# A change to a kernel

A Trainium2 kernel in raw Bass. Each change is traced through the code before it is run; then its result is given, and at the end why.

## The inputs

From the reference program:

~~~python
kernel_name = 'mk_adaln_d1_jaxref_r2_370ba4'
~~~

The reference program's inputs, by name, type and shape:

~~~text
L0_attn_x: float32 [8, 2048, 512]
L0_attn_time_decay: float32 [512]
L0_attn_time_first: float32 [512]
L0_attn_Wk: float32 [512, 512]
L0_attn_Wv: float32 [512, 512]
L0_attn_Wr: float32 [512, 512]
L0_attn_Wo: float32 [512, 512]
L0_attn_ln_gamma: float32 [512]
L0_attn_ln_beta: float32 [512]
L0_ffn_router_w0: float32 [512, 32]
L0_ffn_wg0: float32 [32, 512, 256]
L0_ffn_wu0: float32 [32, 512, 256]
L0_ffn_wd0: float32 [32, 256, 512]
L0_ffn_router_w1: float32 [512, 32]
L0_ffn_wg1: float32 [32, 512, 256]
L0_ffn_wu1: float32 [32, 512, 256]
L0_ffn_wd1: float32 [32, 256, 512]
L0_c: float32 [8, 512]
L0_wmod: float32 [512, 3072]
~~~

## The kernel

This version passes the check below. Parts that the changes do not touch are left out, as marked.

~~~python
from contextlib import ExitStack
import concourse.bass as bass
import concourse.mybir as mybir
P = 128
F32 = mybir.dt.float32
F32R = mybir.dt.float32r
BF16 = mybir.dt.bfloat16
U32 = mybir.dt.uint32
ALU = mybir.AluOpType
ACT = mybir.ActivationFunctionType
AX_X = mybir.AxisListType.X
EPS = 1e-5
# ... lines 13 to 16 left out
CA1, SA, CB1, SB, GA, GBH = range(6)
# ... lines 18 to 28 left out
    for sem, value in waits:
# ... lines 30 to 66 left out
def build(nc, x, vec, wkvr, wo, rw, wex, cT, wmod, out):
    B, T, C = x.shape
# ... lines 69 to 77 left out
    TILES = 2 * N // P + E
    SLOTS = G * TILES
    COLS = -(-SLOTS // P)
    assert SPB == 4 and KC == 4 and C == BANK and TILES % 8 == 0 and N % P == 0 and E == B * 4
    assert GROUPS * SPB % NBANK == 0 and SPLITS == 6 * 6 and WROW == 6 * 512
    xf = x.rearrange("b t c -> (b t) c")
    mod_d = nc.dram_tensor("mod_d", (B, 6 * C), F32, kind="Internal").ap()
    h2g_d = nc.dram_tensor("h2g_d", (N + 2 * P, 2 * C), F32, kind="Internal").ap()
    list_d = nc.dram_tensor("list_d", ((ROWS + 1) * P, 2), F32, kind="Internal").ap()
    wsp_d = nc.dram_tensor("wsp_d", (GE * P, 2 * WROW), F32, kind="Internal").ap()
    with ExitStack() as whole:
        ident = whole.enter_context(nc.sbuf_tensor("ident", [P, P], F32))
        ps = whole.enter_context(nc.psum_tensor("ps", [P, NBANK, BANK], F32))
        base = whole.enter_context(nc.sbuf_tensor("base", [P, GE], F32))
        first_entry = whole.enter_context(nc.sbuf_tensor("first_entry", [P, GE], F32))
        slot = whole.enter_context(nc.sbuf_tensor("slot", [P, COLS], U32))
        sidx = whole.enter_context(nc.sbuf_tensor("sidx", [P, 2, TJ * G * 2], U32))
        pairs = whole.enter_context(nc.sbuf_tensor("pairs", [P, 2, TJ * G * 2, 2], F32))
        with nc.cleanup_on_exit():
            stage_a(nc, locals())
        stage_c(nc, locals())
def stage_a(nc, L):
    B, KC, GE, E, G, C = L["B"], L["KC"], L["GE"], L["E"], L["G"], L["C"]
    N, wex, out = L["N"], L["wex"], L["out"]
    ps, ident, base, first_entry = L["ps"], L["ident"], L["base"], L["first_entry"]
    sidx, pairs = L["sidx"], L["pairs"]
    xf, mod_d, h2g_d, list_d, wsp_d = L["xf"], L["mod_d"], L["h2g_d"], L["list_d"], L["wsp_d"]
    ROWS = L["ROWS"]
    R = TJ * G
    with ExitStack() as ctx:
        def sb(name, shape, dt=F32):
            return ctx.enter_context(nc.sbuf_tensor(name, shape, dt))
        def sem(name):
            return nc.alloc_semaphore(name)
        xin = sb("xin", [P, 4, TJ, C])
        hb = sb("hb", [P, TJ, C])
        h2T = sb("h2T", [P, KC, TT])
        xTh = sb("xTh", [P, KC, TT], F32R)
        xTl = sb("xTl", [P, KC, TT], F32R)
        wTh = sb("wTh", [P, 3, KC, C], F32R)
        wTl = sb("wTl", [P, 3, KC, C], F32R)
        woh = sb("woh", [P, KC, C], F32R)
        wol = sb("wol", [P, KC, C], F32R)
        pw = sb("pw", [P, KC, TT])
        gs = sb("gs", [P, KC, 4])
        cs = sb("cs", [P, 2, TT + 1])
        cr = sb("cr", [P, KC])
        sg = sb("sg", [P, 2, TT])
        aa = sb("aa", [P, 2, TT])
        sTh = sb("sTh", [P, KC, TT], F32R)
        sTl = sb("sTl", [P, KC, TT], F32R)
        h2 = sb("h2", [P, TJ, C])
        sraw = sb("sraw", [P, 4, C])
        shigh = sb("shigh", [P, 4, C], F32R)
        rws = sb("rws", [P, KC, GE])
        lgt = sb("lgt", [P, R, E])
        m8 = sb("m8", [P, R, 8])
        i8 = sb("i8", [P, R, 8], U32)
        ixf = sb("ixf", [P, R, 2])
        nm = sb("nm", [P, R])
        d2 = sb("d2", [P, R])
        e2 = sb("e2", [P, R])
        den = sb("den", [P, R])
        hit = sb("hit", [P, 2, R, E])
        hits = sb("hits", [P, TJ, GE], BF16)
        qq = sb("qq", [P, TJ, GE])
        slf = sb("slf", [P, 2, R])
        mod = sb("mod", [P, 5, C])
        iota = sb("iota", [P, E])
        ones = sb("ones", [P, 1])
        tri = sb("tri", [P, P], BF16)
        oneb = sb("oneb", [P, P], BF16)
        bias = sb("bias", [P, 3, KC])
        tdc = sb("tdc", [P, KC])
        tfc = sb("tfc", [P, KC])
        gmc = sb("gmc", [P, KC])
        btc = sb("btc", [P, KC])
        half = sb("half", [P, TJ])
        stf, mvf, vaf, rsf = sb("stf", [P, TJ, 6]), sb("mvf", [P, TJ, 3]), sb("vaf", [P, TJ]), sb("rsf", [P, TJ])
        nmg = sb("nmg", [P, TJ])
# ... lines 158 to 168 stand in the diff
        proj_done = sem("proj_done")
        backT_done = sem("backT_done")
        logit_done = sem("logit_done")
        frontT_done = sem("frontT_done")
        out_done = sem("out_done")
        rank_done = sem("rank_done")
        k_biased = sem("k_biased")
        r_sig = sem("r_sig")
        s_hi = sem("s_hi")
        h2T_copied = sem("h2T_copied")
        lg_copied = sem("lg_copied")
        x_hi = sem("x_hi")
        stg_hi = sem("stg_hi")
        exped = sem("exped")
        z_ready = sem("z_ready")
        s_ready, s_split = sem("s_ready"), sem("s_split")
        f_rstd, g_rstd, b_rstd = sem("f_rstd"), sem("g_rstd"), sem("b_rstd")
        f_stats, f_aggr, f_var = sem("f_stats"), sem("f_aggr"), sem("f_var")
        h_half, h_ready = sem("h_half"), sem("h_ready")
        g_stats, g_aggr, g_var = sem("g_stats"), sem("g_aggr"), sem("g_var")
        g_nm = sem("g_nm")
        x_split = sem("x_split")
        kv_ready, carry, wk_ready, scan = sem("kv_ready"), sem("carry"), sem("wk_ready"), sem("scan")
        carried = sem("carried")
        wkv_ready = sem("wkv_ready")
        x1_ready = sem("x1_ready")
        b_stats, b_aggr, b_var = sem("b_stats"), sem("b_aggr"), sem("b_var")
        h2_half, h2_ready = sem("h2_half"), sem("h2_ready")
        top_max, top_idx = sem("top_max"), sem("top_idx")
        top_kept, idx_f, hit_ready, hits_ready = sem("top_kept"), sem("idx_f"), sem("hit_ready"), sem("hits_ready")
        rank_read, base_moved, at_hit, at_sum = sem("rank_read"), sem("base_moved"), sem("at_hit"), sem("at_sum")
        slot_ready, id_ready, w_ready = sem("slot_ready"), sem("id_ready"), sem("w_ready")
        wo_scaled = sem("wo_scaled")
        low_pool, low_dve = sem("low_pool"), sem("low_dve")
        def low_of(j):
            return low_dve if j % PER_STEP in DVE_LOW else low_pool
        def bank(s, q):
            return ps[:, (s * GROUPS + q) % NBANK, :]
        def worked(n, q):
            if n < 0:
                return n == -1 and FRONTT <= q < FRONTT + KC
            behind = 2 if q == RANK else 1 if OUTP <= q < RANK or BACKT <= q < BACKT + KC or q == LOGIT else 0
            return n - behind >= 0 and n - behind < 4 * B
        def bank_free(pe, b, s, q):
            at = s * GROUPS + q - NBANK
            while isinstance(b, int) and at > -GROUPS and not worked(4 * b + at // GROUPS, at % GROUPS):
                at -= NBANK
            s0, q0 = at // GROUPS, at % GROUPS
            if q0 == LOGIT:
                who, m, v, s0 = lg_copied, 1, 1, s0 - 1
            elif BACKT <= q0 < BACKT + KC:
                who, m, v, s0 = h2T_copied, 4, q0 - BACKT + 1, s0 - 1
            elif q0 >= FRONTT:
                who, m, v, s0 = x_split, 4, q0 - FRONTT + 1, s0 + 1
            elif q0 == RANK:
                who, m, v, s0 = base_moved, 1, 1, s0 - 2
            elif OUTP <= q0 < RANK:
                who, m, v, s0 = x1_ready, 4, q0 - OUTP + 1, s0 - 1
            else:
                dc = next(i for i in range(KC) if q0 in PROJ[i])
                who, m, v = (scan, wkv_ready, r_sig)[PROJ[dc].index(q0)], 4, dc + 1
            wait(pe, who, cnt(b, s0, m, v))
        block = ctx.enter_context(nc.Block())
        @block.sync
        def _(sp):
            def load_x(b, s):
                row = (b * (4 * TT) + s * TT) if s < 4 else ((b + 1) % B) * (4 * TT) + (s - 4) * TT
                gate(sp, (x1_out, cnt(b, s - 4, 16, 16)), (h2_half, cnt(b, s - 4, 4, 4)))
                sp.dma_start(xin[:, s % 4], xf[bass.ds(row, TT), :].rearrange("(j p) c -> p j c", p=P)
                             ).then_inc(x_in[s % 4], 16)
            def store_x1(b, s):
                wait(sp, x1_ready, cnt(b, s, 4, 4))
                row = b * (4 * TT) + s * TT
                sp.dma_start(out[bass.ds(row, TT), :].rearrange("(j p) c -> p j c", p=P), xin[:, s % 4]
                             ).then_inc(x1_out, 16)
            def store_h2(b, s):
                gate(sp, (h2_ready, cnt(b, s, 4, 4)))
                row = b * (4 * TT) + s * TT
                sp.dma_start(h2g_d[bass.ds(row, TT), 0:C].rearrange("(j p) c -> p j c", p=P), h2[:]
                             ).then_inc(h2_out, 16)
            def spread_gate(b, part):
                sp.dma_start(h2g_d[bass.ds(b * (4 * TT) + part * P, P), C:2 * C],
                             mod_d[bass.ds(b, 1), GBH * C:(GBH + 1) * C].to_broadcast([P, C])
                             ).then_inc(gb_out, 16)
            def load_mod(b, first, n, sem_):
                sp.dma_start(mod[:, first:first + n, :].rearrange("p r c -> p (r c)"),
                             mod_d[bass.ds(b, 1), first * C:(first + n) * C].to_broadcast([P, n * C])
                             ).then_inc(sem_, 16)
            def split_at(b, j):
                e, part = split_no(j) // 6, split_no(j) % 6
                if e < 4:
                    return wex[0], bass.ds(b * (4 * P) + e * P, P), bass.ds(b * (4 * P) + e * P, P), part
                return wex[1], bass.ds(b * (2 * P) + (e - 4) * P, P), bass.ds(b * (2 * P) + (E + e - 4) * P, P), part
            def stage_out(b, j):
                wait(sp, low_of(j), lows(b, j))
                if j not in WO_PART:
                    _, _, rows, part = split_at(b, j)
                    for col, tile in zip(PARTS[part], (shigh[:, j % 4].bitcast(F32), sraw[:, j % 4])):
                        sp.dma_start(wsp_d[rows, col:col + C], tile).then_inc(stg_out[j % 4], 16)
            def stage_in(b, j):
                at = b
                if j >= JOBS:
                    b, j, at = b + 1, j - JOBS, (b + 1) % B
                gate(sp, (low_of(j - 4), lows(b, j - 4)), (stg_out[j % 4], jout(b, j - 4)))
                if j in WO_PART:
                    k = WO_PART[j]
                    sp.dma_start(sraw[:, j % 4], L["wo"][k * P:(k + 1) * P, :]).then_inc(stg_in[j % 4], 16)
                else:
                    src, rows, _, part = split_at(at, j)
                    sp.dma_start(sraw[:, j % 4], src[rows, part * C:(part + 1) * C]).then_inc(stg_in[j % 4], 16)
            def step(b, s, first):
                def turn(i):
                    j = s * PER_STEP + i
                    if i % 2 == 0 and i < 8:
                        spread_gate(b, s * 4 + i // 2)
                    if not (first and j == 0):
                        stage_out(b - 1 if j == 0 else b, (j - 1) % JOBS)
                    stage_in(b, j + 2)
                turn(0)
                load_x(b, s + 2)
                turn(1)
                turn(2)
                if s == 2:
                    gate(sp, (wo_scaled, 4 * b + 4), (h_ready, cnt(b, 3, 4, 4)))
                    load_mod((b + 1) % B, CA1, 2, modf_in)
                    load_mod((b + 1) % B, GA, 1, ga_in)
                turn(3)
                turn(4)
                if not (first and s == 0):
                    store_x1(b, s - 1)
                    store_h2(b, s - 1)
                if s == 0 and not first:
                    wait(sp, h2_ready, cnt(b, -1, 4, 4))
                    load_mod(b, CB1, 2, modb_in)
                for i in range(5, PER_STEP):
# ... lines 304 to 311 stand in the diff
                step(0, s, True)
            with sp.Fori(1, B) as b:
                for s in range(4):
                    step(b, s, False)
            store_x1(B, -1)
            store_h2(B, -1)
            stage_out(B - 1, JOBS - 1)
            sp.wait_ge(x1_out, 16 * 4 * B)
            sp.wait_ge(h2_out, 16 * 4 * B)
            sp.wait_ge(gb_out, 16 * 16 * B)
            for i in range(4):
                sp.wait_ge(stg_out[i], 32 * SPLITS // 4 * B)
            for par in range(2):
                sp.wait_ge(x_in[par], 16 * (B + 1))
                sp.wait_ge(x_in[2 + par], 16 * B)
            sp.wait_ge(modf_in, 16 * (B + 1))
            sp.wait_ge(ga_in, 16 * (B + 1))
            for i in range(4):
                sp.wait_ge(stg_in[i], 16 * (JOBS // 4 * B + (i < 2)))
        @block.tensor
        def _(pe):
            def split3(o, lh, ll, rh, rl, first, last):
                nc.tensor.matmul(o, lh, rh, start=first, stop=False)
                nc.tensor.matmul(o, lh, rl, start=False, stop=False)
                return nc.tensor.matmul(o, ll, rh, start=False, stop=last)
            def project(b, s, dc, parts=(0, 1, 2)):
                d = slice(dc * P, (dc + 1) * P)
                for w in parts:
                    q = PROJ[dc][w]
                    bank_free(pe, b, s, q)
                    for k in range(KC):
                        if dc == 0 and w == 0:
                            pe.wait_ge(x_split, cnt(b, s, 4, k + 1))
                        last = split3(bank(s, q), wTh[:, w, k, d], wTl[:, w, k, d],
                                      xTh[:, k, :], xTl[:, k, :], k == 0, k == KC - 1)
                    last.then_inc(proj_done, 1)
            def back(b, s):
                pe.wait_ge(h2_ready, cnt(b, s - 1, 4, 4))
                for k in range(KC):
                    bank_free(pe, b, s, BACKT + k)
                    for j in range(TJ):
                        last = nc.tensor.transpose(bank(s, BACKT + k)[:, j * P:(j + 1) * P],
                                                   h2[:, j, k * P:(k + 1) * P], ident[:])
                    last.then_inc(backT_done, 1)
            def logits(b, s):
                bank_free(pe, b, s, LOGIT)
                pe.wait_ge(h2T_copied, cnt(b, s - 1, 4, 4))
                for j in range(TJ):
                    for k in range(KC):
                        last = nc.tensor.matmul(bank(s, LOGIT)[:, j * GE:(j + 1) * GE],
                                                h2T[:, k, j * P:(j + 1) * P], rws[:, k, :],
                                                start=(k == 0), stop=(k == KC - 1))
                last.then_inc(logit_done, 1)
            def front(b, s):
                pe.wait_ge(z_ready, cnt(b, s + 1, 4, 4))
                for k in range(KC):
                    bank_free(pe, b, s, FRONTT + k)
                    for j in range(TJ):
                        last = nc.tensor.transpose(bank(s, FRONTT + k)[:, j * P:(j + 1) * P],
                                                   hb[:, j, k * P:(k + 1) * P], ident[:])
                    last.then_inc(frontT_done, 1)
            def output(b, s):
                pe.wait_ge(s_split, cnt(b, s - 1, 4, 4))
                if s == 1:
                    pe.wait_ge(low_of(3), lows(b, 3))
                    pe.wait_ge(low_of(5), lows(b, 5))
                for j in range(TJ):
                    t = slice(j * P, (j + 1) * P)
                    bank_free(pe, b, s, OUTP + j)
                    for k in range(KC):
                        last = split3(bank(s, OUTP + j), sTh[:, k, t], sTl[:, k, t],
                                      woh[:, k, :], wol[:, k, :], k == 0, k == KC - 1)
                    last.then_inc(out_done, 1)
            def ranks(b, s):
                bank_free(pe, b, s, RANK)
                pe.wait_ge(hits_ready, cnt(b, s - 2, 1, 1))
                o = bank(s, RANK)
                for j in range(TJ):
                    for i in range(j):
                        nc.tensor.matmul(o[:, j * GE:(j + 1) * GE], oneb[:], hits[:, i, :], start=(i == 0), stop=False)
# ... lines 392 to 422 left out
        def _(act):
# ... lines 424 to 439 left out
            def stage_hi(b, j):
# ... lines 441 to 445 left out
                else:
                    dst = shigh[:, j % 4]
                nc.scalar.copy(dst, sraw[:, j % 4]).then_inc(stg_hi, 1)
# ... lines 449 to 456 left out
            def turned(b, s):
                for k in range(KC):
                    act.wait_ge(backT_done, cnt(b, s - 1, 4, k + 1))
                    wait(act, logit_done, cnt(b, s - 2, 1, 1))
                    if k == 0 and isinstance(b, int) and b == 0 and s == 1:
                        act.wait_ge(listed, 32)
# ... lines 463 to 478 left out
            def step(b, s, first):
# ... lines 480 to 496 left out
                if back_too:
                    turned(b, s)
# ... lines 499 to 520 left out
            turned(B, 0)
# ... lines 522 to 524 left out
        def _(pool):
# ... lines 526 to 534 left out
            def scale_wo(b, j):
                if WO_PART[j] == 0:
                    pool.wait_ge(ga_in, (b + 1) * 16 if isinstance(b, int) else b * 16 + 16)
                pool.wait_ge(stg_in[j % 4], jin(b, j))
                nc.gpsimd.tensor_tensor(sraw[:, j % 4], sraw[:, j % 4], mod[:, GA, :], ALU.mult).then_inc(wo_scaled, 1)
            def stage_lo(b, j):
# ... lines 541 to 543 left out
                else:
                    dst, high = sraw[:, j % 4].bitcast(F32R), shigh[:, j % 4]
                nc.gpsimd.tensor_tensor(dst, sraw[:, j % 4], high.bitcast(F32), ALU.subtract).then_inc(low_pool, 1)
# ... lines 547 to 554 left out
            def scatter(b, s, first, last):
                if first == 0:
                    if isinstance(b, int) and b == 0 and s == 0:
                        pool.wait_ge(listed, 32)
# ... lines 559 to 611 left out
        def _(dve):
            V = nc.vector
            def norm_front(b, s, part):
                u = s % 4
                if part == 0:
                    dve.wait_ge(x_in[u], 16 * (b + s // 4 + 1) if isinstance(b, int) else b * 16 + (s // 4 + 1) * 16)
# ... lines 618 to 627 left out
                elif part == 1:
                    if s % 4 == 0:
                        row = b + s // 4
                        dve.wait_ge(modf_in, 16 * (row + 1) if isinstance(b, int) else b * 16 + (s // 4 + 1) * 16)
                    wait(dve, frontT_done, cnt(b, s - 1, 4, 4))
                    for j in range(TJ):
                        V.scalar_tensor_tensor(out=hb[:, j, :], in0=xin[:, u, j, :], scalar=mvf[:, j, 0:1],
                                               in1=mod[:, CA1, :], op0=ALU.subtract, op1=ALU.mult).then_inc(h_half, 1)
                elif part == 2:
                    dve.wait_ge(f_rstd, cnt(b, s, 1, 1))
                    for j in range(TJ):
                        dve.wait_ge(h_half, cnt(b, s, 4, j + 1))
                        V.scalar_tensor_tensor(out=hb[:, j, :], in0=hb[:, j, :], scalar=rsf[:, j:j + 1],
                                               in1=mod[:, SA, :], op0=ALU.mult, op1=ALU.add).then_inc(h_ready, 1)
# ... lines 642 to 662 left out
            def chunk(b, s, dc):
# ... lines 664 to 679 left out
                V.tensor_tensor_scan(cs[:, dc % 2, 1:TT + 1], ones[:, 0:1].to_broadcast([P, TT]), wk,
# ... lines 681 to 700 left out
            def modulate(b, s):
                if s == 0:
                    dve.wait_ge(modb_in, (b + 1) * 16 if isinstance(b, int) else b * 16 + 16)
                wait(dve, h2_out, cnt(b, s - 1, 16, 16))
                wait(dve, backT_done, cnt(b, s - 1, 4, 4))
                for j in range(TJ):
                    V.scalar_tensor_tensor(out=h2[:, j, :], in0=xin[:, s % 4, j, :], scalar=mvb[:, j, 0:1],
                                           in1=mod[:, CB1, :], op0=ALU.subtract, op1=ALU.mult).then_inc(h2_half, 1)
                dve.wait_ge(b_rstd, cnt(b, s, 1, 1))
                for j in range(TJ):
                    dve.wait_ge(h2_half, cnt(b, s, 4, j + 1))
                    V.scalar_tensor_tensor(out=h2[:, j, :], in0=h2[:, j, :], scalar=rsb[:, j:j + 1],
                                           in1=mod[:, SB, :], op0=ALU.mult, op1=ALU.add).then_inc(h2_ready, 1)
            def stage_lo(b, j):
                dve.wait_ge(stg_hi, jn(b, j, 1, 1))
                if j in WO_PART:
                    dst, high = wol[:, WO_PART[j], :], woh[:, WO_PART[j], :]
                else:
                    dst, high = sraw[:, j % 4].bitcast(F32R), shigh[:, j % 4]
                V.tensor_tensor(dst, sraw[:, j % 4], high.bitcast(F32), ALU.subtract).then_inc(low_dve, 1)
            def topk(b, s):
                for r in range(R):
                    if r == 0:
                        gate(dve, (lg_copied, cnt(b, s, 1, 1)),
                             (top_idx, cnt(b, s - 1, 8, 8)), (top_kept, cnt(b, s - 1, 2, 2)))
                    V.max(m8[:, r, :], lgt[:, r, :]).then_inc(top_max, 1)
                for r in range(R):
                    gate(dve, (top_max, cnt(b, s, 8, r + 1)), (idx_f, cnt(b, s - 1, 1, 1)))
                    V.max_index(i8[:, r, :], m8[:, r, :], lgt[:, r, :]).then_inc(top_idx, 1)
                wait(dve, exped, cnt(b, s - 1, 9, 9))
                V.tensor_scalar(nm[:], m8[:, :, 0], -1.0, None, ALU.mult).then_inc(top_kept, 1)
                V.tensor_tensor(d2[:], m8[:, :, 1], m8[:, :, 0], ALU.subtract).then_inc(top_kept, 1)
                dve.wait_ge(top_idx, cnt(b, s, 8, 8))
                wait(dve, hit_ready, cnt(b, s - 1, 1, 1))
                V.tensor_copy(ixf[:], i8[:, :, 0:2]).then_inc(idx_f, 1)
                dve.wait_ge(idx_f, cnt(b, s, 1, 1))
                wait(dve, at_sum, cnt(b, s - 1, 1, 1))
                if isinstance(b, int) and b == 0 and s == 0:
                    dve.wait_ge(zeroed, 96)
                V.tensor_tensor(hit[:], iota[:].unsqueeze(1).unsqueeze(1).to_broadcast([P, 2, R, E]),
                                ixf[:].rearrange("p r k -> p k r").unsqueeze(3).to_broadcast([P, 2, R, E]),
                                ALU.is_equal).then_inc(hit_ready, 1)
                dve.wait_ge(hit_ready, cnt(b, s, 1, 1))
                wait(dve, rank_done, cnt(b, s - 1, 1, 1))
                V.tensor_tensor(hits[:].rearrange("p j e -> p (j e)"), hit[:, 0].rearrange("p r e -> p (r e)"),
                                hit[:, 1].rearrange("p r e -> p (r e)"), ALU.add).then_inc(hits_ready, 1)
            def place(b, s):
                u = s % 2
                o = bank(s + 2, RANK)
                dve.wait_ge(rank_done, cnt(b, s, 1, 1))
                wait(dve, base_moved, cnt(b, s - 1, 1, 1))
                wait(dve, at_hit, cnt(b, s - 1, 1, 1))
                V.tensor_tensor(qq[:], o[:, 0:TJ * GE].rearrange("p (j e) -> p j e", j=TJ),
                                base[:].unsqueeze(1).to_broadcast([P, TJ, GE]), ALU.add).then_inc(rank_read, 1)
                dve.wait_ge(rank_read, cnt(b, s, 1, 1))
                V.tensor_tensor(base[:], o[:, TJ * GE:(TJ + 1) * GE], base[:], ALU.add).then_inc(base_moved, 1)
                dve.wait_ge(base_moved, cnt(b, s, 1, 1))
                V.tensor_tensor(hit[:].rearrange("p k r e -> p k (r e)"), hit[:].rearrange("p k r e -> p k (r e)"),
                                qq[:].rearrange("p j e -> p (j e)").unsqueeze(1).to_broadcast([P, 2, R * E]),
                                ALU.mult).then_inc(at_hit, 1)
                dve.wait_ge(at_hit, cnt(b, s, 1, 1))
                wait(dve, slot_ready, cnt(b, s - 1, 1, 1))
                V.tensor_reduce(slf[:], hit[:], AX_X, ALU.add).then_inc(at_sum, 1)
                dve.wait_ge(exped, cnt(b, s, 9, 9))
                wait(dve, scattered[u], dcnt(b, s - 2, 16))
                wv = pairs[:, u, :, 1].rearrange("p (r k) -> p r k", k=2)
                V.reciprocal(wv[:, :, 0], den[:]).then_inc(w_ready, 1)
                dve.wait_ge(w_ready, cnt(b, s, 2, 1))
                V.tensor_tensor(wv[:, :, 1], e2[:], wv[:, :, 0], ALU.mult).then_inc(w_ready, 1)
                V.tensor_scalar(pairs[:, u, :, 0], pairs[:, u, :, 0], 2.0 * TT, None, ALU.add).then_inc(id_ready, 1)
                dve.wait_ge(at_sum, cnt(b, s, 1, 1))
                V.tensor_copy(sidx[:, u, :].rearrange("p (r k) -> p k r", k=2), slf[:]).then_inc(slot_ready, 1)
            def step(b, s, first):
                norm_front(b, s + 1, 1)
                if not (first and s < 2):
                    topk(b, s - 2)
                chunk(b, s, 0)
                norm_front(b, s + 1, 2)
                if not (first and s == 0):
                    residual(b, s - 1)
                norm_front(b, s + 1, 3)
                if not (first and s < 2):
                    place(b, s - 2)
                if not (first and s == 0):
                    modulate(b, s - 1)
                stage_lo(b, s * PER_STEP + 4)
                chunk(b, s, 1)
                stage_lo(b, s * PER_STEP + 5)
                chunk(b, s, 2)
                stage_lo(b, s * PER_STEP + 6)
                norm_front(b, s + 2, 0)
                chunk(b, s, 3)
                split_x(b, s)
            for part in range(4):
                norm_front(0, 0, part)
            split_x(0, -1)
            norm_front(0, 1, 0)
            for s in range(4):
                step(0, s, True)
            with dve.Fori(1, B) as b:
                for s in range(4):
                    step(b, s, False)
            topk(B, -2)
            place(B, -2)
            residual(B, -1)
            modulate(B, -1)
            topk(B, -1)
            place(B, -1)
def setup(nc, L, A):
    B, KC, C, E, GE = L["B"], L["KC"], L["C"], L["E"], L["GE"]
# ... lines 811 to 820 stand in the diff
    wm = [hb[:], sraw[:], shigh[:].bitcast(F32)]
    cin = aa[:, 0, 0:KC * B].rearrange("p (k b) -> p k b", k=KC)
    csig = aa[:, 1, 0:KC * B].rearrange("p (k b) -> p k b", k=KC)
    csil = sg[:, 0, 0:KC * B].rearrange("p (k b) -> p k b", k=KC)
    tdn = sg[:, 0, KC * B:KC * B + KC]
    mrow = [mod[0:B, i, :] for i in range(5)] + [cs[0:B, 0, 0:C]]
    ORDER = (SA, CA1, GA, SB, CB1, GBH)
    with ExitStack() as ctx:
        def sem(name):
            return nc.alloc_semaphore(name)
        small_in, rw_in = sem("s_small_in"), sem("s_rw_in")
        raw_in = [sem(f"s_raw_in{i}") for i in range(3)]
        wm_in = [sem(f"s_wm_in{i}") for i in range(3)]
# ... lines 834 to 840 stand in the diff
            sp.dma_start(aa[:, 0, 0:KC * B], L["cT"]).then_inc(small_in, 16)
            for i, t in enumerate((tdc, tfc, gmc, btc)):
                sp.dma_start(t[:], L["vec"][i]).then_inc(small_in, 16)
            def load_wm(i):
                if i >= 3:
                    sp.wait_ge(modded, i - 2)
                sp.dma_start(wm[i % 3], L["wmod"][:, i * C:(i + 1) * C].rearrange("(k p) d -> p k d", p=P)
                             ).then_inc(wm_in[i % 3], 16)
            load_wm(0)
            load_wm(1)
            for w in range(3):
                sp.dma_start(raw[w], L["wkvr"][w].rearrange("(k p) d -> p k d", p=P)).then_inc(raw_in[w], 16)
            for s in range(2):
                sp.dma_start(xin[:, s], xf[s * TT:(s + 1) * TT, :].rearrange("(j p) c -> p j c", p=P)).then_inc(x_in[s], 16)
            for i in range(2, 6):
                load_wm(i)
# ... lines 857 to 863 stand in the diff
            g = nc.gpsimd
            g.memset(ident[:], 0.0).then_inc(filled, 1)
            g.memset(tri[:], 1.0).then_inc(filled, 1)
            g.memset(oneb[:], 1.0)
            g.memset(ones[:], 1.0)
            g.memset(half[:], -0.5)
            for t in (A["mvf"], A["mvg"], A["mvb"]):
                g.memset(t[:, :, 2:3], EPS)
            g.memset(hit[:], 0.0).then_inc(made, 1)
            pattern = h2T[:].rearrange("p k t -> p (k t)").rearrange("p (a n c) -> p a n c", a=8, c=2)
            g.memset(pattern[:, :, :, 1], 0.0)
            pool.wait_ge(made, 1)
            g.iota(pattern[:, :, :, 0], [[0, 8], [1, P]], base=L["N"], channel_multiplier=0,
                   allow_small_or_imprecise_dtypes=True).then_inc(made, 1)
            ids = pairs[:].rearrange("p u (j k) c -> p u j k c", j=TJ)[:, :, :, :, 0]
            for u in range(2):
                g.iota(ids[:, u], [[P, TJ], [0, 4]], base=(u - 2) * TT, channel_multiplier=1,
                       allow_small_or_imprecise_dtypes=True)
            for t in (L["base"], L["first_entry"]):
                g.iota(t[:], [[L["N"], GE]], base=0, channel_multiplier=0, allow_small_or_imprecise_dtypes=True)
            g.iota(L["slot"][:], [[P, L["COLS"]]], base=0, channel_multiplier=1)
            g.iota(iota[:], [[1, E]], base=0, channel_multiplier=0, allow_small_or_imprecise_dtypes=True)
            pool.wait_ge(filled, 2)
            g.affine_select(out=ident[:], in_=ident[:], compare_op=ALU.not_equal, fill=1.0, base=0,
                            pattern=[[-1, P]], channel_multiplier=1)
            g.affine_select(out=tri[:], in_=tri[:], compare_op=ALU.is_gt, fill=0.0, base=0,
                            pattern=[[1, P]], channel_multiplier=-1)
        @block.scalar
        def _(act):
            act.wait_ge(small_in, 80)
            nc.scalar.activation(tdc[:], tdc[:], ACT.Sigmoid).then_inc(sig, 1)
            nc.scalar.activation(tfc[:], tfc[:], ACT.Sigmoid).then_inc(sig, 1)
            nc.scalar.activation(csig, cin, ACT.Sigmoid).then_inc(sig, 1)
            for w in range(3):
                act.wait_ge(raw_in[w], 16)
                for k in range(KC):
                    nc.scalar.activation(wTh[:, w, k, :], raw[w][:, k, :], ACT.Copy, scale=gmc[:, k:k + 1]).then_inc(hi, 1)
            act.wait_ge(made, 2)
            zero = hit[:].rearrange("p k r e -> p (k r e)")
            for at in (N, N + P):
                for half_ in range(2):
                    act.dma_start(h2g_d[at:at + P, half_ * C:(half_ + 1) * C], zero).then_inc(zeroed, 16)
                act.dma_start(out[at:at + P, :], zero).then_inc(zeroed, 16)
            pattern = h2T[:].rearrange("p k t -> p (k t)")
            act.dma_start(list_d[ROWS * P:(ROWS + 1) * P, :].rearrange("n c -> (n c)").unsqueeze(0),
                          pattern[0:1, 0:2 * P]).then_inc(listed, 16)
            rows = list_d[0:ROWS * P, :].rearrange("(p a n) c -> p a (n c)", p=P, n=8 * P)
            act.dma_start(rows, pattern.unsqueeze(1).to_broadcast([P, ROWS // (8 * P), 8 * P * 2])).then_inc(listed, 16)
        @block.tensor
        def _(pe):
            def row(i):
                pe.wait_ge(wm_in[i % 3], 16 * (i // 3 + 1))
                for k in range(KC):
                    last = nc.tensor.matmul(ps[0:B, i, :], csil[:, k, :], wm[i % 3][:, k, :],
                                            start=(k == 0), stop=(k == KC - 1))
                last.then_inc(modded, 1)
            pe.wait_ge(silu, 1)
            row(0)
            row(1)
            pe.wait_ge(small_in, 80)
            for w in range(3):
                pe.wait_ge(raw_in[w], 16)
                if w == 2:
                    pe.wait_ge(row_kept, 1)
                for k in range(KC):
                    last = nc.tensor.matmul(ps[0:1, 6 + w % 2, :], btc[:, k:k + 1], raw[w][:, k, :],
                                            start=(k == 0), stop=(k == KC - 1))
                last.then_inc(biased, 1)
                row(2 + w)
            for w in range(3):
                if w == 0:
                    pe.wait_ge(made, 1)
                    pe.wait_ge(row_kept, 3)
                for dc in range(KC):
                    at = w * KC + dc
                    last = nc.tensor.matmul(ps[:, 6, at:at + 1], brow[w][:, dc * P:(dc + 1) * P],
                                            ones[0:1, :], start=True, stop=True)
            last.then_inc(turned, 1)
            row(5)
        @block.vector
        def _(dve):
# ... lines 945 to 956 left out
            while m < TT:
                V.tensor_tensor(pw[:, :, m:2 * m], pw[:, :, 0:m], tdn.unsqueeze(2).to_broadcast([P, KC, m]),
# ... lines 959 to 965 left out
            def keep_row(i):
# ... lines 967 to 969 left out
                if r in (SA, SB):
                    V.tensor_copy(mrow[i], p).then_inc(row_done, 1)
                elif r in (CA1, CB1):
                    V.tensor_scalar(mrow[i], p, 1.0, None, ALU.add).then_inc(row_done, 1)
                else:
# ... lines 975 to 979 left out
                    V.scalar_tensor_tensor(out=mrow[i], in0=sign, scalar=-1.0, in1=size, op0=ALU.add,
# ... lines 981 to 989 left out
            for w in range(3):
# ... lines 991 to 993 left out
                V.tensor_copy(brow[w], ps[0:1, 6 + w % 2, :]).then_inc(row_kept, 1)
            dve.wait_ge(turned, 1)
            V.tensor_copy(bias[:].rearrange("p w k -> p (w k)"), ps[:, 6, 0:3 * KC])
            keep_row(5)
def stage_c(nc, L):
    KC, C, H, N, E, GE, G, B = L["KC"], L["C"], L["H"], L["N"], L["E"], L["GE"], L["G"], L["B"]
    ROWS, TILES, SLOTS, COLS = L["ROWS"], L["TILES"], L["SLOTS"], L["COLS"]
    ps, ident, base, first_entry = L["ps"], L["ident"], L["base"], L["first_entry"]
    slot, sidx, pairs = L["slot"], L["sidx"], L["pairs"]
    h2g_d, list_d, wsp_d, wex, out = L["h2g_d"], L["list_d"], L["wsp_d"], L["wex"][1], L["out"]
# ... lines 1004 to 1006 left out
    RING = 8
# ... lines 1008 to 1011 left out
    with ExitStack() as ctx:
        def sb(name, shape, dt=F32):
            return ctx.enter_context(nc.sbuf_tensor(f"c_{name}", shape, dt))
        def sem(name):
            return ctx.enter_context(nc.semaphore(f"c_{name}"))
# ... lines 1017 to 1041 left out
        before = sb("before", [1, COLS * P])
# ... lines 1043 to 1056 left out
        numbered, chain, listed, l_in = sem("numbered"), sem("chain"), sem("listed"), sem("l_in")
# ... lines 1058 to 1060 left out
        x_in = [sem(f"x_in{r}") for r in range(RING)]
# ... lines 1062 to 1109 left out
        def _(pool):
            def gather(n):
                nc.gpsimd.indirect_dma_start(
                    out=xg[:, n % RING, :], out_offset=None, in_=h2g_d,
                    in_offset=bass.IndirectOffsetOnAxis(ap=idx[:, n:n + 1], axis=0)).then_inc(x_in[n % RING], 16)
# ... lines 1115 to 1119 left out
            pool.wait_ge(listed, 1)
# ... lines 1121 to 1149 left out
        def _(pe):
# ... lines 1151 to 1154 left out
            def turn_x(it, s):
                r = s % RING
                pe.wait_ge(x_in[r], rnd(it, s, RING))
# ... lines 1158 to 1197 left out
            pe.wait_ge(listed, 1)
# ... lines 1199 to 1281 left out
        def _(dve):
# ... lines 1283 to 1294 left out
            def find_lists():
# ... lines 1296 to 1304 left out
                for g in range(G):
                    last = V.tensor_tensor_scan(cum[:, g * E:(g + 1) * E], ones[:, 0:1].to_broadcast([P, E]),
# ... lines 1307 to 1317 left out
                cumb = cum[:].unsqueeze(1).to_broadcast([P, COLS, GE])
                link(V.tensor_tensor(past[:], cumb, place[:].unsqueeze(2).to_broadcast([P, COLS, GE]), ALU.is_le))
# ... lines 1320 to 1331 left out
                V.tensor_copy(rowu[:], row[:]).then_inc(listed, 1)
# ... lines 1333 to 1410 left out
def kernel(**inputs):
# ... lines 1412 to 1416 left out
    E, C, H = a["L0_ffn_wg0"].shape
# ... lines 1418 to 1444 left out
~~~

## The check

Each version is built for the chip and then run in the instruction-level simulator with its race detector on. The run must end, and the outputs must be finite and agree with the reference within bounds. A version can fail by a data race, a semaphore race, a deadlock, NaN or inf, wrong values, a read of memory that it has not written, or a refusal by the build. The simulator fills memory that was never written with NaN and refuses most reads of bytes that still belong to an earlier tile. The race detector takes semaphore waits and drains, with what follows from them, as order. Queue order serves between TensorE's matmuls and transposes, except in the row-tile case below; on another engine it does not order a compute instruction's write after an earlier compute instruction's read, whatever the distance. It also counts as data races, when nothing orders them, two engines on one PSUM bank and 32-partition quadrant, reads included; two matmuls from different row tiles of one tiling mode into one bank and quadrant; and two Pool instructions in which different Q7 cores both read or both write the same 16 partitions, the cores being counted from each operand's start partition. A wait on an engine's compute instruction covers its earlier compute instructions. Most reads of SBUF or PSUM bytes last written under another tensor's name are refused, padding included.

## Change 1, to the kernel above

~~~diff
--- before.py
+++ after.py
@@ -158,11 +158,11 @@
         stg, mvg, vag, rsg = sb("stg", [P, TJ, 6]), sb("mvg", [P, TJ, 3]), sb("vag", [P, TJ]), sb("rsg", [P, TJ])
         stb, mvb, vab, rsb = sb("stb", [P, TJ, 6]), sb("mvb", [P, TJ, 3]), sb("vab", [P, TJ]), sb("rsb", [P, TJ])
         x_in = [sem(f"x_in{i}") for i in range(4)]
-        mod_out = sem("mod_out")
+        mod_out, modf_in = sem("mod_out"), sem("modf_in")
         listed, zeroed = sem("listed"), sem("zeroed")
         setup(nc, L, locals())
         x1_out, h2_out, gb_out = sem("x1_out"), sem("h2_out"), sem("gb_out")
-        modf_in, modb_in, ga_in = sem("modf_in"), sem("modb_in"), sem("ga_in")
+        modb_in, ga_in = sem("modb_in"), sem("ga_in")
         stg_in = [sem(f"stg_in{i}") for i in range(4)]
         stg_out = [sem(f"stg_out{i}") for i in range(4)]
         scattered = [sem("scattered0"), sem("scattered1")]
@@ -304,8 +304,7 @@
                     turn(i)
             stage_in(0, 0)
             stage_in(0, 1)
-            sp.wait_ge(mod_out, 96)
-            load_mod(0, CA1, 2, modf_in)
+            sp.wait_ge(mod_out, 64)
             load_mod(0, CB1, 2, modb_in)
             load_mod(0, GA, 1, ga_in)
             for s in range(4):
@@ -811,10 +810,10 @@
     ps, ident = L["ps"], L["ident"]
     names = ("xin", "hb", "wTh", "wTl", "pw", "gs", "cs", "h2", "rws", "iota", "ones", "tri",
              "oneb", "bias", "tdc", "tfc", "gmc", "btc", "half", "hit", "h2T", "pairs", "mod", "aa", "sg",
-             "sraw", "shigh", "mod_out", "x_in", "listed", "zeroed")
+             "sraw", "shigh", "mod_out", "modf_in", "x_in", "listed", "zeroed")
     (xin, hb, wTh, wTl, pw, gs, cs, h2, rws, iota, ones, tri,
      oneb, bias, tdc, tfc, gmc, btc, half, hit, h2T, pairs, mod, aa, sg,
-     sraw, shigh, mod_out, x_in, listed, zeroed) = (A[n] for n in names)
+     sraw, shigh, mod_out, modf_in, x_in, listed, zeroed) = (A[n] for n in names)
     N, ROWS, xf, out, h2g_d, list_d = (L[n] for n in ("N", "ROWS", "xf", "out", "h2g_d", "list_d"))
     raw = [xin[:, 2], xin[:, 3], h2[:]]
     brow = [aa[0:1, 1, 0:C], sg[0:1, 1, 0:C], cs[0:1, 1, 0:C]]
@@ -834,7 +833,7 @@
         filled, sel = sem("s_filled"), sem("s_sel")
         sig, biased, hi, lo, bias_kept = sem("s_sig"), sem("s_biased"), sem("s_hi_w"), sem("s_lo_w"), sem("s_bias_kept")
         silu, modded, row_done, chain = sem("s_silu"), sem("s_modded"), sem("s_row_done"), sem("s_chain")
-        made, row_kept, turned = sem("s_made"), sem("s_row_kept"), sem("s_turned")
+        ab_out, made, row_kept, turned = sem("s_ab_out"), sem("s_made"), sem("s_row_kept"), sem("s_turned")
         block = ctx.enter_context(nc.Block())
         @block.sync
         def _(sp):
@@ -857,7 +856,11 @@
             sp.dma_start(rws[:], L["rw"].rearrange("(k p) e -> p k e", p=P)).then_inc(rw_in, 16)
             for i, r in enumerate(ORDER):
                 sp.wait_ge(row_done, i + 1)
-                sp.dma_start(L["mod_d"][:, r * C:(r + 1) * C], mrow[i]).then_inc(mod_out, 16)
+                sp.dma_start(L["mod_d"][:, r * C:(r + 1) * C], mrow[i]).then_inc(ab_out if i < 2 else mod_out, 16)
+                if i == 3:
+                    sp.wait_ge(ab_out, 32)
+                    sp.dma_start(mod[:, CA1:CA1 + 2, :].rearrange("p r c -> p (r c)"),
+                                 L["mod_d"][0:1, CA1 * C:(CA1 + 2) * C].to_broadcast([P, 2 * C])).then_inc(modf_in, 16)
             sp.wait_ge(rw_in, 16)
         @block.gpsimd
         def _(pool):
~~~

### Trace

1. Hunks in diff order.
 - Stage A semaphores: `modf_in` is allocated before `setup(nc, L, locals())`, no longer after it.
 - Stage A sync prologue: the wait on `mod_out` goes from 96 to 64, and `load_mod(0, CA1, 2, modf_in)` is removed.
 - Setup names: `modf_in` is added to the string tuple and to the unpacking tuple.
 - Setup semaphores: a new `ab_out`.
 - Setup sync loop: the stores for i=0,1 increment `ab_out` and the others `mod_out`. At i=3 there is a wait for `ab_out` 32, then a broadcast load of `mod_d[0:1, CA1*C:(CA1+2)*C]` into `mod[:, 0:2, :]`, which increments `modf_in`.

2. Names. `locals()` is captured after `mod_out, modf_in = sem("mod_out"), sem("modf_in")`, so `A["modf_in"]` exists. Both tuples run "..., sraw, shigh, mod_out, modf_in, x_in, listed, zeroed", so the positions match. `ab_out, made, row_kept, turned` gets four values in the same order, and `ab_out` is bound before the block that uses it. One extra semaphore is live. The printed setup and stage A lists come to roughly a hundred in all, against 256 in hardware, so space does not decide. The hunk closes here.

3. Where the rows sit. `CA1, SA, CB1, SB, GA, GBH = range(6)` and `ORDER = (SA, CA1, GA, SB, CB1, GBH)`.
 - i=0: SA, held in `mod[0:B, 0]`.
 - i=1: CA1, held in `mod[0:B, 1]`.
 - i=2: GA, held in `mod[0:B, 2]`.
 - i=3: SB, held in `mod[0:B, 3]`.
 - i=4: CB1, held in `mod[0:B, 4]`.
 - i=5: GBH, held in `cs[0:B, 0, 0:C]`.
 For SA and CA1 the staging position differs from the final position. The new load overwrites positions 0 and 1, which stage SA and CA1, and its DRAM source is columns 0 to 2C, which are CA1 and SA. Both the source and the overwritten staging therefore depend on exactly the stores i=0 and i=1.

4. Can the load read `mod_d` before those stores land? Two stores at 16 each bring `ab_out` to 32, and nothing else increments it. A wait for 32 needs both complete. The Trainium skill's DMA page says the full 16 per DMA means all data landed, and that a later DMA should be issued only after that wait; queue order would not do. `sp.wait_ge(ab_out, 32)` stands directly in front of the load, so the read of columns 0 to 2C is ordered. The stores of i=2 and i=3 may still be in flight, but they write columns 4C to 5C (GA=4) and 3C to 4C (SB=3), disjoint from it. The later stores write 2C to 3C and 5C to 6C.

5. Can the load overwrite SBUF bytes still in use? Positions 0 and 1 were written by DVE before `row_done` reached 2; SP has waited for 4 by then. Their reads by the two store DMAs are complete at `ab_out` 32. While the load runs, the i=2 and i=3 stores read positions 2 and 3, and DVE's `keep_row(4)` writes position 4 and `keep_row(5)` writes `cs`. None lie in `mod[:, 0:2]`. The operands `sign` and `size` of the GA/GBH branch come from left-out lines; the printed lines give no sign that they alias rows 0 or 1. No printed Pool memset, ACT instruction or PE operand in setup names `mod`. `wm` uses `hb`, `sraw` and `shigh`, separate tensors. No conflict appears.

6. Does i=3 put a deadlock in the way? SP waits for `row_done` 4 and then only for its own issued DMAs. All `load_wm(2..5)`, the raw loads and `rws` are issued before this loop, so PE and DVE need nothing further from SP to produce rows 4 and 5. The extra wait delays issue of i=4 and i=5 by a DMA completion and no more.

7. Values of `mod_out`: the stores i=2,3,4,5 give 4 × 16 = 64, matching `sp.wait_ge(mod_out, 64)`. 64 is reached only when all four are complete. The other printed sites are the increment and this wait; no wait for 96 remains in printed code. What follows on SP:
 - `load_mod(0, CB1, 2, modb_in)` reads columns 2C to 4C (stores i=4 and i=3) and overwrites positions 2 and 3, read by stores i=2 and i=3, all covered.
 - `load_mod(0, GA, 1, ga_in)` reads store i=2 and overwrites position 4, read by store i=4, covered.
 - `spread_gate` reads GBH, store i=5, covered.

8. The removed 96 wait also covered SA and CA1. Who needs that later? `load_mod((b + 1) % B, CA1, 2, modf_in)` reads the other batches' rows in those columns. Each store wrote all B rows (`mod_d[:, r*C:...]`) and SP waited for `ab_out` 32 earlier, so the ordering survives on the same engine.

9. Values of `modf_in`. The setup load brings it to 16 instead of the prologue's load. DVE in `norm_front(0, 0, 1)` waits for `16 * (row + 1)` = 16 before `mod[:, CA1, :]` is read, and `mod[:, SA, :]` is read in part 2 afterwards on DVE. For the next batch, `norm_front(0, 4, 1)` has row=1 and waits for 32; in the loop at b=1, s+1=4, `b * 16 + 32` is 48. The loads at s==2 of batches 0 and 1 supply 32 and 48. The final wait `16 * (B + 1)` counts 1 + B loads, as before.

10. Could increments of two loads mix under the wait for 16? The second load is gated by `(h_ready, cnt(b, 3, 4, 4))`, and DVE reaches that only after its wait for 16. So the first load is complete before the second is issued. The same gate keeps the second load off the rows until their last printed reader in `norm_front` parts 1 and 2 is done.

11. Operand legality. The destination `mod[:, CA1:CA1 + 2, :].rearrange("p r c -> p (r c)")` is the form of `load_mod`, with 128 partitions and 2C contiguous floats. The source `[0:1, ...]` broadcast to `[P, 2 * C]` repeats a source only, which is allowed, and DRAM row 0 equals `bass.ds(0, 1)` at b=0. fp32 to fp32 on SP needs no cast.

12. The load may still run as the setup block ends. Its data is read only behind `modf_in`, which lives in stage A and is drained by SP's last wait. `ab_out` ends at 32 with a wait that saw 32, so no increment is outstanding against a clear.

13. Weighing. The riskiest access is the early write over `mod[:, 0:2, :]`; `sp.wait_ge(ab_out, 32)` closes it for the staging reads and the DRAM source, and the `row_done` wait closes it for the DVE writes. The remaining uncertainty is the left-out `keep_row` temporaries. The forecast is that the version passes.

Verdict before the run: it passes the check (chance of passing: 92 in 100).

### Result

The version failed with a data race.

~~~text
RaceCondition: Single-core race (core 0)
WRITE(cs) without proper synchronization with prior op READ(cs) that updates mod_out to 64, but this WRITE only waited on mod_out >= 0. The prior op is SDMA packets on HWDGE queue of SP (qSPDynamicHW) engines 0,1,2,3,4,5,6,7 (#23 on engine 0).
Prior Instruction I-85 :  SP DMACopy wait:S[s_row_done]>=6 out=[dt.float32@mod_d_set+2560:[[3072, 8], [1, 512]]] in=[dt.float32@cs_set:[[1026, 8], [1, 512]]] queue=qSPDynamicHW mode=Copy oob_is_err=True cce_op=AluOpType.bypass single_packet=False ant_dge_precooked=True  update:S[mod_out]+=16
Current Instruction I-6206 : DVE Memset out=[dt.float32@cs_set:[[1026, 128], [1, 1]]] mode=Const constant=0  update:S[carry]++1
~~~

## Trying a fix

The message's READ is SP's store I-85, issued at `row_done` 6: i=5, whose source `mrow[5]` is `cs[0:B, 0, 0:C]`. The WRITE is DVE Memset I-6206, one element per partition, counted by `carry`; it is likely in the left-out part of `chunk`. The stores i=2 to 5 bring `mod_out` to 64. Before the change, DVE's `modf_in` wait in `norm_front` also covered this read, because SP issued that load after `mod_out` 96. The new load at i=3 precedes the stores i=4 and i=5, so `modf_in` 16 no longer covers I-85. SP's own wait for 64 does not order DVE. DVE needs `mod_out` 64 before the first `chunk`; placed after the prologue's norm work, it leaves the early load usable. The other staging rows are overwritten only by SP loads behind their store waits.

~~~diff
--- before.py
+++ after.py
@@ -795,4 +795,5 @@
             split_x(0, -1)
             norm_front(0, 1, 0)
+            dve.wait_ge(mod_out, 64)
             for s in range(4):
                 step(0, s, True)
~~~

`mod_out` reaches 64 only when stores i=2 to 5 are complete, so every `cs` write after the DVE prologue follows I-85's read. All six stores are issued in setup and need nothing from stage A's DVE, so no deadlock arises. The count takes no other increment. What remains is a memset placed before this line in left-out code, or another access that relied on the old `modf_in` chain; both look unlikely. Chance of passing: 91 in 100.

The patched version passed the check.

The run confirms that `dve.wait_ge(mod_out, 64)` closes the race, and the check found no second fault behind it; the patched version was not run on a chip. The patch cures the fault and keeps the early load. It gives up the overlap of the last stores with `norm_front(0, 1, 1)`; a wait just before the first `chunk(b, s, 0)` would keep that. Placing the Memset in `chunk` is a guess at left-out lines.

## Why change 1 failed

The rule is on the Trainium skill's DMA page: only the full completion count shows a DMA done. In the passing kernel the first `modf_in` load came after all six stores, so its completion vouched for their reads of the staging buffers too. Nothing on a chip orders the overwrite either, so a late store could send zeros or scan values to `mod_d`. How likely that is was not measured.

The trace in hindsight. Step 8 went wrong. It asked what the removed 96 wait had covered, but only for SA and CA1 and only on SP. Step 9 then checked that `modf_in` still reaches 16, not what that 16 used to prove to DVE.

Step 7 closed GBH with "`spread_gate` reads GBH, store i=5, covered", which concerns the DRAM result and leaves out the staging buffer. Step 5 named `cs` only as the target of `keep_row(5)`, although step 3 had listed it as the staging row for i=5. No step looked for the next writer of `cs`.

The printed code showed one: `chunk` has `V.tensor_tensor_scan(cs[:, dc % 2, 1:TT + 1], ...`, which overlaps that row at dc 0. No printed DVE wait before it requires the i=5 store to finish. Step 13 placed the doubt in `keep_row` temporaries instead.

To carry over. When a DMA is moved ahead of a semaphore wait, list every engine that waited on that DMA's own semaphore and every buffer the old wait released to it through that chain. Find each buffer's next writer, staging buffers of still-running stores included.
